# Reordering of work inside a slot on the vector and tensor engines (layer-norm statistics, row maxima, score matmuls)

A Trainium2 kernel in raw Bass, reviewed for correctness before it was run.

## The reference

~~~python
import numpy as np
import jax
import jax.numpy as jnp
def _softmax(x, axis=-1):
    return jax.nn.softmax(x, axis=axis)
def _gelu(x):
    return jax.nn.gelu(x, approximate=True)
def _silu(x):
    return jax.nn.silu(x)
def _sigmoid(x):
    return jax.nn.sigmoid(x)
def _layernorm(x, axis=-1, eps=1e-05):
    m = jnp.mean(x, axis=axis, keepdims=True)
    v = jnp.var(x, axis=axis, keepdims=True)
    return (x - m) / jnp.sqrt(v + eps)
def _scatter_add(tgt, idx, src, axis=0):
    return tgt.at[idx].add(src)
def _segment_sum(src, seg, n):
    return jax.ops.segment_sum(src, seg, n)
kernel_name = 'mk_prb_d1_jaxref_r4_faa65b'
def setup_inputs(seed: int=0):
    np.random.seed(seed)
    _w = jnp.asarray
    def _L0_attn_setup():
        import jax, jax.numpy as jnp
        import numpy as np
        B, T = (4, 512)
        D_MODEL = 256
        N_HEADS = 8
        HEAD_DIM = 64
        KV_LRANK = 64
        def _orthogonalize_per_head(w):
            chunks = w.reshape(N_HEADS, HEAD_DIM, D_MODEL)
            def ns(m):
                A = m @ m.T
                Bm = 1.5 * jnp.eye(HEAD_DIM, dtype=m.dtype) - 0.5 * A
                return Bm @ m
            return jax.vmap(ns)(chunks).reshape(w.shape)
        key = jax.random.key(seed)
        ks = jax.random.split(key, 6)
        def lin(k, out_dim, in_dim):
            bound = 1.0 / np.sqrt(in_dim)
            return jax.random.uniform(k, (out_dim, in_dim), jnp.float32, -bound, bound)
        Wq = _orthogonalize_per_head(lin(ks[0], N_HEADS * HEAD_DIM, D_MODEL))
        return {'x': jax.random.normal(ks[1], (B, T, D_MODEL), jnp.float32), 'Wq': Wq, 'Wkv_down': lin(ks[2], KV_LRANK, D_MODEL), 'Wk_up': lin(ks[3], N_HEADS * HEAD_DIM, KV_LRANK), 'Wv_up': lin(ks[4], N_HEADS * HEAD_DIM, KV_LRANK), 'Wo': lin(ks[5], D_MODEL, N_HEADS * HEAD_DIM)}
    _L0_attn_in = _L0_attn_setup()
    def _L0_ffn_setup():
        import jax, jax.numpy as jnp
        import numpy as np
        BLOCK = 16
        _GRID = jnp.array([0.0, 0.5, 1.0, 1.5, 2.0, 3.0, 4.0, 6.0], dtype=jnp.float32)
        _MID = jnp.array([0.25, 0.75, 1.25, 1.75, 2.5, 3.5, 5.0], dtype=jnp.float32)
        def fp4_quant_dequant(x):
            shape = x.shape
            xb = x.reshape(shape[:-1] + (shape[-1] // BLOCK, BLOCK))
            scale = jnp.max(jnp.abs(xb), axis=-1, keepdims=True) / 6.0
            scale = jnp.maximum(scale, jnp.float32(1e-12))
            xn = xb / scale
            idx = jnp.searchsorted(_MID, jnp.abs(xn))
            q = _GRID[idx] * jnp.sign(xn) * scale
            return q.reshape(shape)
        def fp4_linear(x, w):
            xq = fp4_quant_dequant(x)
            wq = fp4_quant_dequant(w)
            return jnp.einsum('bsk,nk->bsn', xq, wq)
        key = jax.random.key(seed)
        k1, k2, k3, k4 = jax.random.split(key, 4)
        H, I = (256, 704)
        x = jax.random.normal(k1, (4, 1024, H), dtype=jnp.float32)
        w_gate = jax.random.normal(k2, (I, H), dtype=jnp.float32) * 0.02
        w_up = jax.random.normal(k3, (I, H), dtype=jnp.float32) * 0.02
        w_down = jax.random.normal(k4, (H, I), dtype=jnp.float32) * 0.02
        return {'x': x, 'w_gate': w_gate, 'w_up': w_up, 'w_down': w_down}
    _L0_ffn_in = _L0_ffn_setup()
    _d = {'L0_attn_x': _L0_attn_in['x'], 'L0_attn_Wq': _L0_attn_in['Wq'], 'L0_attn_Wkv_down': _L0_attn_in['Wkv_down'], 'L0_attn_Wk_up': _L0_attn_in['Wk_up'], 'L0_attn_Wv_up': _L0_attn_in['Wv_up'], 'L0_attn_Wo': _L0_attn_in['Wo'], 'L0_ffn_w_gate': _L0_ffn_in['w_gate'], 'L0_ffn_w_up': _L0_ffn_in['w_up'], 'L0_ffn_w_down': _L0_ffn_in['w_down']}
    _x0 = _d['L0_attn_x']
    _d['L0_attn_x'] = jax.random.normal(jax.random.fold_in(jax.random.key(seed), 1), (16, 512, 256), dtype=_x0.dtype)
    del _x0
    return _d
def reference(L0_attn_x, L0_attn_Wq, L0_attn_Wkv_down, L0_attn_Wk_up, L0_attn_Wv_up, L0_attn_Wo, L0_ffn_w_gate, L0_ffn_w_up, L0_ffn_w_down):
    def _L0_attn_ref(x, Wq, Wkv_down, Wk_up, Wv_up, Wo):
        import jax, jax.numpy as jnp
        import numpy as np
        B, T = (4, 512)
        D_MODEL = 256
        N_HEADS = 8
        HEAD_DIM = 64
        KV_LRANK = 64
        def _orthogonalize_per_head(w):
            chunks = w.reshape(N_HEADS, HEAD_DIM, D_MODEL)
            def ns(m):
                A = m @ m.T
                Bm = 1.5 * jnp.eye(HEAD_DIM, dtype=m.dtype) - 0.5 * A
                return Bm @ m
            return jax.vmap(ns)(chunks).reshape(w.shape)
        b, t, _ = x.shape
        q = (x @ Wq.T).reshape(b, t, N_HEADS, HEAD_DIM)
        kv_latent = x @ Wkv_down.T
        k = (kv_latent @ Wk_up.T).reshape(b, t, N_HEADS, HEAD_DIM)
        v = (kv_latent @ Wv_up.T).reshape(b, t, N_HEADS, HEAD_DIM)
        scale = HEAD_DIM ** (-0.5)
        scores = jnp.einsum('bqhd,bkhd->bhqk', q, k) * scale
        attn = jax.nn.softmax(scores, axis=-1)
        out = jnp.einsum('bhqk,bkhd->bqhd', attn, v)
        out = out.reshape(b, t, N_HEADS * HEAD_DIM)
        return out @ Wo.T
    def _L0_ffn_ref(x, w_gate, w_up, w_down):
        import jax, jax.numpy as jnp
        import numpy as np
        BLOCK = 16
        _GRID = jnp.array([0.0, 0.5, 1.0, 1.5, 2.0, 3.0, 4.0, 6.0], dtype=jnp.float32)
        _MID = jnp.array([0.25, 0.75, 1.25, 1.75, 2.5, 3.5, 5.0], dtype=jnp.float32)
        def fp4_quant_dequant(x):
            shape = x.shape
            xb = x.reshape(shape[:-1] + (shape[-1] // BLOCK, BLOCK))
            scale = jnp.max(jnp.abs(xb), axis=-1, keepdims=True) / 6.0
            scale = jnp.maximum(scale, jnp.float32(1e-12))
            xn = xb / scale
            idx = jnp.searchsorted(_MID, jnp.abs(xn))
            q = _GRID[idx] * jnp.sign(xn) * scale
            return q.reshape(shape)
        def fp4_linear(x, w):
            xq = fp4_quant_dequant(x)
            wq = fp4_quant_dequant(w)
            return jnp.einsum('bsk,nk->bsn', xq, wq)
        gate = fp4_linear(x, w_gate)
        y = fp4_linear(x, w_up)
        h = jax.nn.silu(gate) * y
        return fp4_linear(h, w_down)
    x = L0_attn_x
    xn = _layernorm(x, axis=-1)
    x = x + _L0_attn_ref(xn, L0_attn_Wq, L0_attn_Wkv_down, L0_attn_Wk_up, L0_attn_Wv_up, L0_attn_Wo) + _L0_ffn_ref(xn, L0_ffn_w_gate, L0_ffn_w_up, L0_ffn_w_down)
    return x
_drawn_inputs = setup_inputs
def setup_inputs(seed=0):
    import zlib
    import numpy as np
    out = dict(_drawn_inputs(seed))
    spreads = {}
    factors = {'L0_attn_Wq': 7.928,
     'L0_attn_Wkv_down': 6.075,
     'L0_attn_Wk_up': 7.83,
     'L0_attn_Wv_up': 5.112,
     'L0_attn_Wo': 5.029,
     'L0_ffn_w_gate': 8.0,
     'L0_ffn_w_up': 8.0,
     'L0_ffn_w_down': 8.0}
    for name, (base, spread) in spreads.items():
        noise = np.random.default_rng([zlib.crc32(name.encode()), seed]).standard_normal(out[name].shape)
        drawn = base * np.exp(spread * noise) if base else spread * noise
        out[name] = jnp.asarray(drawn.astype(out[name].dtype))
    for name, factor in factors.items():
        out[name] = (out[name] * factor).astype(out[name].dtype)
    return out
~~~

## The kernel before

This version passed the check below.

Parts that the change does not touch are left out, as marked.

~~~python
from contextlib import ExitStack
import concourse.bass as bass
from concourse import mybir
ALU = mybir.AluOpType
ACT = mybir.ActivationFunctionType
AX = mybir.AxisListType
F32 = mybir.dt.float32
F32R = mybir.dt.float32r
U32 = mybir.dt.uint32
P = 128
BLOCK = 16
EXPONENT = 0x7F800000
MAGIC = 1.5 * 2.0 ** 22
LEAST_SCALE = 1e-12
SHRINK = 1.0 + 2.0 ** -22
LN_EPS = 1e-5
SCALE_STEPS = 4
ROUND_STEPS = 3
class At:
    def __init__(self, c, k=0, i=None):
        self.c, self.k, self.i = c, k, i
    def plus(self, d):
# ... lines 23 to 27 left out
    def value(self):
        return self.c if self.i is None else self.i * self.k + self.c
    def n(self, per=1, add=0):
        return self.times(per, add).value()
    def any(self, per=1, add=0):
        return self.i is not None or self.c * per + add > 0
    def within(self, n):
        return self.i is not None or 0 <= self.c < n
def transformer_layer(nc, x, Wq, Wkv_down, Wk_up, Wv_up, Wo, w_gate, w_up, w_down, out):
    B, T, D = x.shape
    R = Wkv_down.shape[0]
    HD = Wq.shape[0]
    DH = 64
    H = HD // DH
    I = w_gate.shape[0]
    PAIRS = H // 2
    QH = 4
    CH = T // P
    KD = D // P
    HALF = I // 2
    IB = [(a, min(P, HALF - a)) for a in range(0, HALF, P)]
    NB = len(IB)
    SLOTS = B * H
    assert R == DH == 64 and H == 2 * CH and T == 512 and KD == 2 and HALF % BLOCK == 0 and NB == 3
    assert B % 2 == 0 and B >= 6
    with ExitStack() as ctx:
        def sb(name, shape, dt=F32):
            return ctx.enter_context(nc.sbuf_tensor(name, shape, dt))
        def sem(name):
            return ctx.enter_context(nc.semaphore(name))
# ... lines 58 to 69 left out
        with nc.sbuf_tensor("weights_in", [P, 3 * CH * T], F32) as stage:
# ... lines 71 to 85 left out
        NBH, NBX = HALF // BLOCK, D // BLOCK
# ... lines 87 to 107 left out
        inv_rows = nc.dram_tensor("inv_rows", (2, T), F32).ap()
        aflat = acc[:, :, :, :].rearrange("p a b c -> p (a b c)")
        NR = -(-I // P)
# ... lines 111 to 123 left out
        def psum(name):
            return ctx.enter_context(nc.psum_tensor(name, [P, 512], F32))
# ... lines 126 to 223 left out
        LEAD = [At(c) for c in range(-H - 1, 0)]
        TAIL = [At(SLOTS + c) for c in range(6)]
# ... lines 226 to 262 left out
        EARLY = list(early_jobs())
        JOBS = EARLY + list(late_jobs())
        WBANKS = [st[0], st[1], po, m0]
        LOWS = [sum(job[5] is not None for job in JOBS[:n]) for n in range(len(JOBS) + 1)]
# ... lines 267 to 273 left out
        WQUANT = []
# ... lines 275 to 280 left out
        def _(sp):
            def load_x(s, c):
                if s.i is None and s.c == 1 and c == 0:
                    sp.wait_ge(w_psum, len(EARLY))
                if s.i is None and s.c >= 2:
                    sp.wait_ge(down_taken, s.plus(-2).n(H, 2 * c + 1))
                sp.dma_start(x_in[:, s.c % 2, c, :], x[s.value(), c * P:(c + 1) * P, :]).then_inc(x_loaded[s.c % 2][c], 16)
# ... lines 288 to 304 left out
            def slot(t):
                u = t.plus(-2)
                if u.within(SLOTS):
                    sp.wait_ge(raw_done, u.n(1, 1))
                    sp.dma_start(den[:, u.c % 2, :], raw[R:R + 1, u.c % 2, :]).then_inc(den_moved, 16)
                u = t.plus(1)
                if u.within(SLOTS):
# ... lines 312 to 314 left out
                if u.within(SLOTS):
                    sp.wait_ge(inv_done, u.n(1, 1))
                    sp.dma_start(inv_rows[u.c % 2].rearrange("(p j) -> p j", p=32), inv_den[:, u.c % 2, :]).then_inc(inv_stored, 16)
                m = wov_half(t.plus(-1))
                if m is not None:
# ... lines 320 to 324 left out
                s = t.plus(-3).over(H).plus(2)
                if t.c % 2 and s.plus(-1).within(B - 1):
                    load_x(s, (t.c - 3) % H // 2)
                if u.within(SLOTS):
                    sp.wait_ge(inv_stored, u.n(16, 16))
                    sp.dma_start(inv_b[:, u.c % 2, :], inv_rows[u.c % 2:u.c % 2 + 1, :].broadcast_to([R, T])).then_inc(inv_spread, 16)
            lead_slots(slot)
# ... lines 332 to 336 left out
        def _(pool):
# ... lines 338 to 345 left out
            def times_blocks(dst, src, per_block):
                rows, cols = src.shape
                return pool.tensor_tensor(blocks(dst), blocks(src),
                                          per_block.unsqueeze(2).broadcast_to([rows, cols // BLOCK, BLOCK]), ALU.mult)
            def weight_norm(q):
                w, rows, cols = WQUANT[q]
# ... lines 352 to 354 left out
                times_blocks(w_set(q)[0:rows, 0:cols], w[0:rows, :], w_small[q % 4][0:rows, 3, 0:cols // BLOCK]).then_inc(w_norm_done, 1)
            def weights(t, half):
                for q in lead_work(t)[0][half:half + 1]:
                    w, rows, cols = WQUANT[q]
# ... lines 359 to 363 left out
                    pool.wait_ge(w_round, ROUND_STEPS * (q + 1))
                    pool.tensor_tensor(ratio, ratio, hid[0:rows, q % 2, 0:cols], ALU.subtract).then_inc(w_grid, 1)
                    pool.wait_ge(w_grid, q + 1)
                    times_blocks(w[0:rows, :], ratio, w_small[q % 4][0:rows, 1, 0:cols // BLOCK]).then_inc(wq_done, 1)
            def probs_low(t, kc):
                if t.within(SLOTS):
                    pool.wait_ge(exp_done, t.n(CH, kc + 1))
                    if t.any(CH, kc + 1 - CH):
                        pool.wait_ge(pv_done, t.n(CH, kc + 1 - CH))
                    pool.tensor_tensor(probs_lo[:, kc, :], probs[:, kc, :], probs_hi[:, kc, :].bitcast(F32),
                                       ALU.subtract).then_inc(p_lo_pool, 1)
            def slot(t):
                u = t.plus(-3)
                if u.within(SLOTS):
                    v, m = u.c % 2, u.over(2)
                    pool.wait_ge(inv_spread, u.n(16, 16))
                    if m.any():
                        pool.wait_ge(on_hi_done, m.n())
                    if m.any():
                        pool.wait_ge(on_lo_done, m.n())
                    if v and t.within(SLOTS):
                        pool.wait_ge(p_lo_pool, t.n(CH - 1))
                    elif v:
                        pool.wait_ge(p_lo_pool, SLOTS * (CH - 1))
                        if t.c > SLOTS:
                            pool.wait_ge(hq_done, SLOTS)
                            pool.wait_ge(on_done, u.n())
                    pool.tensor_tensor(on[v * R:(v + 1) * R, :], raw[0:R, v, :], inv_b[:, v, :], ALU.mult).then_inc(on_done, 1)
                    if v:
                        pool.wait_ge(on_done, u.n(1, 1))
                w = t.plus(-1)
                if w.within(SLOTS):
                    pool.wait_ge(h_round, w.n(ROUND_STEPS, ROUND_STEPS))
                    if w.any(1, -1):
                        pool.wait_ge(ht_psum, w.n(1, -1))
                    pool.tensor_tensor(h_norm[:, :], h_norm[:, :], hid[:, w.c % 2, :], ALU.subtract).then_inc(h_grid, 1)
                    pool.wait_ge(h_grid, w.n(1, 1))
                    times_blocks(hq[:, w.c % 2, 0:HALF], h_norm[:, :], h_small[:, w.c % 2, 1, :]).then_inc(hq_done, 1)
                n = norm_chunk(w)
                if n is not None:
                    pool.wait_ge(x_round, n.n(ROUND_STEPS, ROUND_STEPS))
                    if n.any(1, -1):
                        pool.wait_ge(xt_psum, n.n(1, -1))
                    pool.tensor_tensor(x_norm[:, :], x_norm[:, :], xq[:, n.c % 2, :], ALU.subtract).then_inc(x_grid, 1)
                    pool.wait_ge(x_grid, n.n(1, 1))
                    times_blocks(xq[:, n.c % 2, :], x_norm[:, :], x_small[:, n.c % 2, 1, :]).then_inc(xq_done, 1)
                n = norm_chunk(t)
                if n is not None:
                    pool.wait_ge(stats_step, n.n(4, 4))
                    pool.tensor_tensor(rstd[:, n.c % 2, 1:2], rstd[:, n.c % 2, 0:1], minus_half[:, :],
                                       ALU.pow).then_inc(rstd_step, 1)
                if t.i is None and t.c < 0:
                    weights(t, 0)
                probs_low(t, 0)
                if t.within(SLOTS):
                    if t.any():
                        pool.wait_ge(hq_done, t.n())
                    pool.wait_ge(h_scales, t.n(SCALE_STEPS, SCALE_STEPS))
                    times_blocks(h_norm[:, :], hid[:, t.c % 2, :], h_small[:, t.c % 2, 3, :]).then_inc(h_norm_done, 1)
                probs_low(t, 1)
                if n is not None:
                    if n.any():
                        pool.wait_ge(xq_done, n.n())
                    pool.wait_ge(x_scales, n.n(SCALE_STEPS, SCALE_STEPS))
                    times_blocks(x_norm[:, :], xn[:, n.c % 2, :], x_small[:, n.c % 2, 3, :]).then_inc(x_norm_done, 1)
                if t.i is None and t.c < 0:
                    weights(t, 1)
                probs_low(t, 2)
                if u.within(SLOTS) and u.c % 2:
                    m = u.over(2)
                    pool.wait_ge(on_hi_done, m.n(1, 1))
                    if m.over(PAIRS).any(2):
                        pool.wait_ge(wov_psum, m.over(PAIRS).n(2))
                    pool.tensor_tensor(on_lo[:, m.c % PAIRS, :], on[:, :], on_hi[:, m.c % PAIRS, :].bitcast(F32),
                                       ALU.subtract).then_inc(on_lo_done, 1)
            lead_slots(slot)
            all_slots(pool, slot)
        @block.scalar
        def _(act):
# ... lines 443 to 447 left out
            def slot(t):
                def exp(kc):
                    if t.within(SLOTS):
                        act.wait_ge(st_psum, t.n(CH, kc + 1))
                        if t.any(CH, kc + 1 - CH):
                            act.wait_ge(pv_done, t.n(CH, kc + 1 - CH))
                        act.activation(probs_hi[:, kc, :], st[kc % 2][:, :], ACT.Exp).then_inc(exp_hi_done, 1)
                        if kc == CH - 1 and t.any():
                            act.wait_ge(p_lo_dve, t.n())
                        elif kc < CH - 1 and t.any(CH - 1, kc + 2 - CH):
                            act.wait_ge(p_lo_pool, t.n(CH - 1, kc + 2 - CH))
                        act.activation(probs[:, kc, :], st[kc % 2][:, :], ACT.Exp).then_inc(exp_done, 1)
                if t.within(SLOTS):
                    act.wait_ge(gate_psum, t.n(1, 1))
                    if t.any(1, -1):
                        act.wait_ge(h_grid, t.n(1, -1))
                    act.activation(hid[:, t.c % 2, :], m0[:, 0:HALF], ACT.Tanh, scale=0.5).then_inc(tanh_done, 1)
                u = t.plus(1)
                if u.within(SLOTS):
                    act.wait_ge(mt_psum, u.n(1, 1))
                    if u.over(2).any(16):
                        act.wait_ge(neg_placed[u.c % 2], u.over(2).n(16))
                    act.activation(neg_max[:, u.c % 2, :], m2[0:CH, 0:P], ACT.Copy, scale=-1.0).then_inc(neg_done, 1)
                u = t.plus(-2)
                if u.within(SLOTS):
                    act.wait_ge(ht_psum, u.n(1, 1))
                    act.activation(ht_hi[:, u.c % 2, :, :], m2[:, 0:NB * P].rearrange("p (k q) -> p k q", k=NB),
                                   ACT.Copy).then_inc(ht_hi_done, 1)
                exp(0)
                exp(1)
                u = t.plus(-1)
                if u.within(SLOTS):
                    act.wait_ge(pv_done, u.n(CH, CH))
                    if u.any(1, -1):
                        act.wait_ge(on_done, u.n(1, -1))
                    act.activation(raw[:, u.c % 2, :], po[:, :], ACT.Copy).then_inc(raw_done, 1)
# ... lines 484 to 486 left out
                if s is not None:
                    act.wait_ge(lat_psum, s.n(1, 1))
                    act.activation(lat[:, s.c % 2, :], m1[:, :], ACT.Copy).then_inc(lat_hi_done, 1)
                    act.activation(lat1[0:R, s.c % 2, :], m1[0:R, :], ACT.Copy).then_inc(lat_hi_done, 1)
                m = q_pair(t)
                if m is not None:
                    act.wait_ge(q_psum, m.n(1, 1))
                    if m.any(2 * CH, -2 * CH):
                        act.wait_ge(st_psum, m.n(2 * CH, -2 * CH))
                    for u in range(2):
                        for v in range(2):
                            act.activation(q_hi[v * R:(v + 1) * R, 2 * m.c % QH + u, :], m1[u * R:(u + 1) * R, :],
                                           ACT.Copy).then_inc(q_hi_done, 1)
                n = next_chunk(t)
                if n is not None:
                    c, b = n.c % CH, n.over(CH).c % 2
                    act.wait_ge(xt_psum, n.n(1, 1))
                    act.activation(xt_hi[:, b, :, c * P:(c + 1) * P], m2[:, :].rearrange("p (k q) -> p k q", k=2 * KD),
                                   ACT.Copy).then_inc(xt_hi_done, 1)
                s = ltok_seq(t)
                if s is not None:
                    act.wait_ge(ltok_psum, s.n(1, 1))
                    act.activation(lat_tok[:, s.c % 2, :, 0:R], m2[:, :].rearrange("p (c r) -> p c r", c=CH)[:, :, 0:R],
                                   ACT.Copy).then_inc(ltok_part, 1)
                u = t.plus(-3)
                if u.within(SLOTS) and u.c % 2:
                    m = u.over(2)
                    act.wait_ge(on_done, u.n(1, 1))
                    if m.over(PAIRS).any(2):
                        act.wait_ge(wov_psum, m.over(PAIRS).n(2))
                    act.activation(on_hi[:, m.c % PAIRS, :], on[:, :], ACT.Copy).then_inc(on_hi_done, 1)
# ... lines 518 to 522 left out
        def _(dve):
            def scales(src, small, step, done):
                rows, cols = src.shape
                b = src.rearrange("p (b e) -> p b e", e=BLOCK)
                least = 2 * LEAST_SCALE if step is h_scales else LEAST_SCALE
                dve.tensor_reduce(small[:, 0, :], b, AX.X, ALU.max, apply_absolute_value=True).then_inc(step, 1)
                dve.wait_ge(step, done.n(SCALE_STEPS, 1))
                dve.tensor_scalar(small[:, 2, :], small[:, 0, :], SHRINK / 6.0, SHRINK * least, ALU.mult, ALU.max).then_inc(step, 1)
                dve.tensor_scalar(small[:, 1, :], small[:, 0, :], 1.0 / 6.0, least, ALU.mult, ALU.max).then_inc(step, 1)
                dve.wait_ge(step, done.n(SCALE_STEPS, 2))
                dve.reciprocal(small[:, 3, :], small[:, 2, :]).then_inc(step, 1)
            def to_grid(a, e, step, done):
                dve.tensor_scalar(e.bitcast(U32), a.bitcast(U32), EXPONENT, None, ALU.bitwise_and).then_inc(step, 1)
                dve.wait_ge(step, done.n(ROUND_STEPS, 1))
                dve.tensor_scalar(e, e, 1.0, MAGIC, ALU.max, ALU.mult).then_inc(step, 1)
                dve.wait_ge(step, done.n(ROUND_STEPS, 2))
                dve.tensor_tensor(a, a, e, ALU.add).then_inc(step, 1)
            def jobs(numbers):
                for n in numbers:
                    _, _, rows, cols, hi, lo, factor = JOBS[n]
                    if lo is not None:
                        dve.wait_ge(w_hi_done, n + 1)
                        dve.scalar_tensor_tensor(lo, WBANKS[n % 4][0:rows, 0:cols], factor, hi.bitcast(F32),
                                                 ALU.mult, ALU.subtract).then_inc(w_lo_done, 1)
            def max_rows(t, qc):
                u = t.plus(2)
                if u.within(SLOTS):
                    dve.wait_ge(mx_psum, u.n(CH, qc + 1))
                    dve.tensor_reduce(row_max[:, u.c % 2, qc:qc + 1], mx[qc % 2][:, :], AX.X, ALU.max).then_inc(mx_taken, 1)
            def weight_scales(q):
                w, rows, cols = WQUANT[q]
                if q in (0, NR, 2 * NR):
                    dve.wait_ge(f_loaded[q // NR], 16 * (2 if q < 2 * NR else 1))
                if q >= 4:
                    dve.wait_ge(wq_done, q - 3)
                scales(w[0:rows, :], w_small[q % 4][0:rows, :, 0:cols // BLOCK], w_scales, At(q))
            def weights(t, half):
                for q in lead_work(t)[0][half:half + 1]:
                    w, rows, cols = WQUANT[q]
                    for a in range(q + 2 if q else 0, min(q + 3, len(WQUANT))):
                        weight_scales(a)
                    dve.wait_ge(w_norm_done, q + 1)
                    if q >= 2:
                        dve.wait_ge(w_grid, q - 1)
                    to_grid(w_set(q)[0:rows, 0:cols], hid[0:rows, q % 2, 0:cols], w_round, At(q))
            def slot(t):
                n = norm_chunk(t)
                if n is not None:
                    s, c, b = n.over(CH), n.c % CH, n.c % 2
                    chunk = x_in[:, s.c % 2, c, :]
                    dve.wait_ge(x_loaded[s.c % 2][c], s.over(2).n(16, 16))
                    dve.bn_stats(stats[:, b, :], chunk).then_inc(stats_step, 1)
                    dve.wait_ge(stats_step, n.n(4, 1))
                    dve.memset(rstd[:, b, 0:1], LN_EPS).then_inc(stats_step, 1)
                    dve.bn_aggr(mean_var[:, b, :], stats[:, b, :]).then_inc(stats_step, 1)
                    dve.wait_ge(stats_step, n.n(4, 3))
                    dve.tensor_tensor(rstd[:, b, 0:1], mean_var[:, b, 1:2], rstd[:, b, 0:1], ALU.add).then_inc(stats_step, 1)
                if t.i is None and t.c < 0:
                    weights(t, 0)
                if t.within(SLOTS):
                    h = hid[:, t.c % 2, :]
                    dve.wait_ge(tanh_done, t.n(1, 1))
                    dve.scalar_tensor_tensor(h, h, 1.0, m0[:, 0:HALF], ALU.add, ALU.mult).then_inc(silu_done, 1)
                    dve.wait_ge(up_psum, t.n(1, 1))
                    dve.wait_ge(silu_done, t.n(1, 1))
                    dve.tensor_tensor(h, h, m1[:, 0:HALF], ALU.mult).then_inc(hid_done, 1)
                max_rows(t, 0)
                u = t.plus(-2)
                if u.within(SLOTS):
                    dve.wait_ge(ht_hi_done, u.n(1, 1))
                    dve.tensor_tensor(ht_lo[:, u.c % 2, :, :], m2[:, 0:NB * P].rearrange("p (k q) -> p k q", k=NB),
                                      ht_hi[:, u.c % 2, :, :].bitcast(F32), ALU.subtract).then_inc(ht_lo_done, 1)
                max_rows(t, 1)
                if u.within(SLOTS):
                    dve.wait_ge(den_moved, u.n(16, 16))
                    if u.any(16, -16):
                        dve.wait_ge(inv_stored, u.n(16, -16))
                    dve.reciprocal(inv_den[:, u.c % 2, :], den[:, u.c % 2, :]).then_inc(inv_done, 1)
                if t.within(SLOTS):
                    dve.wait_ge(hid_done, t.n(1, 1))
                    if t.any(1, -1):
                        dve.wait_ge(hq_done, t.n(1, -1))
                    scales(h, h_small[:, t.c % 2, :, :], h_scales, t)
                max_rows(t, 2)
                max_rows(t, 3)
                if u.within(SLOTS):
                    s, c, j = u.over(H), u.c % H // 2, u.c % 2
                    a = acc[:, s.c % 2, c, :]
                    dve.wait_ge(down_psum, u.n(1, 1))
                    if j:
                        dve.wait_ge(down_taken, u.n())
                        before = a
                    else:
                        if s.over(2).any(16):
                            dve.wait_ge(out_stored[s.c % 2][c // 2], s.over(2).n(16))
                        before = x_in[:, s.c % 2, c, :]
                    dve.tensor_tensor(a, m0[:, 0:D], before, ALU.add).then_inc(down_taken, 1)
                if n is not None:
                    dve.wait_ge(rstd_step, n.n(1, 1))
                    if n.any(1, -1):
                        dve.wait_ge(xt_psum, n.n(1, -1))
                    dve.tensor_scalar(xn[:, b, :], chunk, mean_var[:, b, 0:1], rstd[:, b, 1:2],
                                      ALU.subtract, ALU.mult).then_inc(xn_done, 1)
                    dve.wait_ge(xn_done, n.n(1, 1))
                    if n.any(1, -1):
                        dve.wait_ge(xq_done, n.n(1, -1))
                    scales(xn[:, b, :], x_small[:, b, :, :], x_scales, n)
                if t.within(SLOTS):
                    dve.wait_ge(h_norm_done, t.n(1, 1))
                    to_grid(h_norm[:, :], hid[:, t.c % 2, :], h_round, t)
                s = lat_seq(t)
                if s is not None:
                    dve.wait_ge(lat_hi_done, s.n(2, 1))
                    low = lat[R:P, s.c % 2, :]
                    dve.tensor_tensor(low, m1[R:P, :], low.bitcast(F32), ALU.subtract).then_inc(lat_lo_done, 1)
                m = q_pair(t)
                if m is not None:
                    for v in range(2):
                        h = 2 * m.c % QH + v
                        dve.wait_ge(q_hi_done, m.n(4, 2 * v + 2))
                        dve.tensor_tensor(q_lo[0:R, h, :], m1[v * R:(v + 1) * R, :], q_hi[v * R:(v + 1) * R, h, :].bitcast(F32),
                                          ALU.subtract).then_inc(q_lo_done, 1)
                if t.i is None and t.c < 0:
                    weights(t, 1)
                m = wov_half(t)
                if m is not None:
                    s, j = m.over(2), m.c % 2
                    a = acc[:, s.c % 2, 2 * j:2 * j + 2, :].rearrange("p c d -> p (c d)")
                    dve.wait_ge(wov_psum, m.n(1, 1))
                    dve.wait_ge(down_taken, s.n(H, H))
                    dve.tensor_tensor(a, m0[:, :], a, ALU.add).then_inc(out_done, 1)
                m = next_chunk(t)
                if m is not None:
                    c, v = m.c % CH, m.over(CH).c % 2
                    dve.wait_ge(xt_hi_done, m.n(1, 1))
                    dve.tensor_tensor(xt_lo[:, v, :, c * P:(c + 1) * P], m2[:, :].rearrange("p (k q) -> p k q", k=2 * KD),
                                      xt_hi[:, v, :, c * P:(c + 1) * P].bitcast(F32), ALU.subtract).then_inc(xt_lo_done, 1)
                s = ltok_seq(t)
                if s is not None:
                    dve.wait_ge(ltok_part, s.n(1, 1))
                    dve.tensor_copy(lat_tok_lo[:, s.c % 2, :, :],
                                    m2[:, :].rearrange("p (c r) -> p c r", c=CH)[:, :, R:P]).then_inc(ltok_done, 1)
                if t.within(SLOTS):
                    kc = CH - 1
                    dve.wait_ge(exp_done, t.n(CH, CH))
                    dve.tensor_tensor(probs_lo[:, kc, :], probs[:, kc, :], probs_hi[:, kc, :].bitcast(F32),
                                      ALU.subtract).then_inc(p_lo_dve, 1)
                if n is not None:
                    dve.wait_ge(x_norm_done, n.n(1, 1))
                    to_grid(x_norm[:, :], xq[:, n.c % 2, :], x_round, n)
            dve.memset(lat1[R:R + 1, :, :].bitcast(F32), 1.0).then_inc(ones_ready, 1)
            dve.memset(hq[:, :, HALF:NB * P], 0.0).then_inc(ones_ready, 1)
            dve.memset(lat_tok[:, :, :, R:P].bitcast(F32), 1.0).then_inc(ones_ready, 1)
            dve.memset(wd_hi[:, :, NB - 1, :].bitcast(F32), 0.0).then_inc(ones_ready, 1)
            dve.memset(wd_lo[:, :, NB - 1, :].bitcast(F32), 0.0).then_inc(ones_ready, 1)
            for t in LEAD:
                js = lead_work(t)[1]
# ... lines 680 to 683 left out
        def _(pe):
# ... lines 685 to 689 left out
            QUANTS = {}
# ... lines 691 to 735 left out
            def m1_free(t):
# ... lines 737 to 742 left out
                elif t.within(SLOTS):
                    pe.wait_ge(hid_done, t.n(1, 1))
            def m2_free(t):
                if next_chunk(t) is not None:
# ... lines 747 to 751 left out
                elif t.plus(-2).within(SLOTS):
                    pe.wait_ge(ht_hi_done, t.n(1, -1))
                    pe.wait_ge(ht_lo_done, t.n(1, -1))
                elif t.plus(1).within(SLOTS):
                    pe.wait_ge(neg_done, t.n(1, 2))
            def query_scores(t, qc):
                u = t.plus(2)
                if u.within(SLOTS):
                    s, m = u.over(H), u.over(2)
                    if qc == 0:
                        pe.wait_ge(q_hi_done, m.n(4, 2 * (u.c % 2) + 2))
                        pe.wait_ge(lat_hi_done, s.n(2, 2))
                        pe.wait_ge(lat_lo_done, s.n(1, 1))
                    if u.any(CH, qc - 1):
                        pe.wait_ge(mx_taken, u.n(CH, qc - 1))
                    pe.matmul(mx[qc % 2][:, :], q_hi[:, u.c % QH, qc * P:(qc + 1) * P], lat[:, s.c % 2, :],
                              start=True, stop=True).then_inc(mx_psum, 1)
            def turn_hidden(t):
                u = t.plus(-2)
                if u.within(SLOTS):
                    if t.plus(1).within(SLOTS):
                        pe.wait_ge(neg_done, t.n(1, 2))
                    else:
                        m2_free(t.plus(-1))
                    pe.wait_ge(hq_done, u.n(1, 1))
                    for k in range(NB):
                        last = pe.transpose(m2[:, k * P:(k + 1) * P], hq[:, u.c % 2, k * P:(k + 1) * P], ident[:, :])
                    last.then_inc(ht_psum, 1)
            def key_scores(t, kc):
                if t.within(SLOTS):
                    s, h = t.over(H), t.c % QH
                    if kc == 0:
                        pe.wait_ge(q_lo_done, t.n(1, 1))
                        pe.wait_ge(neg_placed[t.c % 2], t.over(2).n(16, 16))
                    if t.any(CH, kc - 1):
                        pe.wait_ge(exp_done, t.n(CH, kc - 1))
                    keys = slice(kc * P, (kc + 1) * P)
                    pe.matmul(st[kc % 2][:, :], lat[:, s.c % 2, keys], q_hi[:, h, :], start=True, stop=False)
                    pe.matmul(st[kc % 2][:, :], lat1[:, s.c % 2, keys], q_lo[:, h, :], start=False, stop=True).then_inc(st_psum, 1)
            def weigh(t, n):
                u, kc = (t.plus(-1), n + 2) if n < 2 else (t, n - 2)
                if u.within(SLOTS):
                    s = u.over(H)
                    if kc == 0:
                        if u.any():
                            pe.wait_ge(raw_done, u.n())
                        pe.wait_ge(ltok_done, s.n(1, 1))
                    pe.wait_ge(exp_done, u.n(CH, kc + 1))
                    pe.matmul(po[:, :], lat_tok[:, s.c % 2, kc, :], probs_hi[:, kc, :], start=(kc == 0), stop=False)
                    pe.matmul(po[0:R, :], lat_tok_lo[:, s.c % 2, kc, :], probs_hi[:, kc, :], start=False, stop=False)
                    if kc < CH - 1:
                        pe.wait_ge(p_lo_pool, u.n(CH - 1, kc + 1))
                    else:
                        pe.wait_ge(p_lo_dve, u.n(1, 1))
                    pe.matmul(po[:, :], lat_tok[:, s.c % 2, kc, :], probs_lo[:, kc, :],
                              start=False, stop=(kc == CH - 1)).then_inc(pv_done, 1)
            def slot(t):
                if t.within(SLOTS):
                    s, c, j = t.over(H), t.c % H // 2, t.c % 2
                    b, tok = s.c % 2, slice(c * P, (c + 1) * P)
                    if wov_half(t.plus(-1)) is not None:
                        pe.wait_ge(out_done, wov_half(t.plus(-1)).n(1, 1))
                    if t.any(1, -2):
                        pe.wait_ge(down_taken, t.n(1, -2))
                    for dst, off, done in ((m0, 0, gate_psum), (m1, I, up_psum)):
                        if off:
                            m1_free(t.plus(-1))
                        cols = slice(off + j * HALF, off + (j + 1) * HALF)
                        limbs(dst[:, 0:HALF], [(xt_hi[:, b, KD + k, tok], xt_lo[:, b, KD + k, tok], wgu_hi[:, k, cols],
                                                wgu_lo[:, k, cols]) for k in range(KD)]).then_inc(done, 1)
                u = t.plus(1)
                if u.within(SLOTS):
                    m2_free(t.plus(-1))
                    pe.wait_ge(mx_taken, u.n(CH, CH))
                    pe.transpose(m2[0:CH, 0:P], row_max[:, u.c % 2, :], ident[:, :]).then_inc(mt_psum, 1)
                query_scores(t, 0)
                query_scores(t, 1)
                key_scores(t, 0)
                turn_hidden(t)
                weigh(t, 0)
                key_scores(t, 1)
                weigh(t, 1)
                query_scores(t, 2)
                query_scores(t, 3)
                u = t.plus(-2)
                if u.within(SLOTS):
                    if t.within(SLOTS):
                        pe.wait_ge(silu_done, t.n(1, 1))
                    else:
                        if u.any():
                            pe.wait_ge(down_taken, u.n())
                    pe.wait_ge(ht_lo_done, u.n(1, 1))
                    b, j = u.c % 2, u.c % 2
                    limbs(m0[:, 0:D], [(ht_hi[:, b, k, :], ht_lo[:, b, k, :], wd_hi[:, j, k, :], wd_lo[:, j, k, :])
                                       for k in range(NB)]).then_inc(down_psum, 1)
                key_scores(t, 2)
                key_scores(t, 3)
                s = lat_seq(t)
                if s is not None or q_pair(t) is not None:
                    if t.within(SLOTS):
                        pe.wait_ge(hid_done, t.n(1, 1))
                    else:
                        m1_free(t.plus(-1))
                        m1_free(t.plus(-2))
                if s is not None:
                    b = s.c % 2
                    pe.wait_ge(xt_lo_done, s.n(CH, CH))
                    limbs(m1[:, :], [(wl_hi[:, k, :], wl_lo[:, k, :], xt_hi[:, b, k, :], xt_lo[:, b, k, :])
                                     for k in range(KD)]).then_inc(lat_psum, 1)
                m = q_pair(t)
                if m is not None:
                    b, cols = m.over(PAIRS).c % 2, slice(m.c % PAIRS * P, (m.c % PAIRS + 1) * P)
                    limbs(m1[:, :], [(wqk_hi[:, k, cols], wqk_lo[:, k, cols], xt_hi[:, b, k, :], xt_lo[:, b, k, :])
                                     for k in range(KD)]).then_inc(q_psum, 1)
                weigh(t, 2)
                m = wov_half(t)
                if m is not None:
                    if t.within(SLOTS):
                        pe.wait_ge(down_taken, t.n(1, -1))
                    else:
                        pe.wait_ge(down_taken, SLOTS)
                    if m.any():
                        pe.wait_ge(out_done, m.n())
                    s = m.over(2)
                    pe.wait_ge(on_hi_done, s.n(PAIRS, PAIRS))
                    pe.wait_ge(on_lo_done, s.n(PAIRS, PAIRS))
                    for c in range(2):
                        tok = slice((2 * (m.c % 2) + c) * P, (2 * (m.c % 2) + c + 1) * P)
                        last = limbs(m0[:, c * D:(c + 1) * D], [(on_hi[:, p, tok], on_lo[:, p, tok], wov_hi[:, p, :], wov_lo[:, p, :])
                                                                for p in range(PAIRS)])
                    last.then_inc(wov_psum, 1)
                n = next_chunk(t)
                s = ltok_seq(t)
                if n is not None or s is not None:
                    if t.plus(-2).within(SLOTS):
                        pe.wait_ge(ht_hi_done, t.n(1, -1))
                        pe.wait_ge(ht_lo_done, t.n(1, -1))
                    elif t.plus(1).within(SLOTS):
                        pe.wait_ge(neg_done, t.n(1, 2))
                    else:
                        m2_free(t.plus(-1))
                        m2_free(t.plus(-2))
                if n is not None:
                    pe.wait_ge(xn_done, n.n(1, 1))
                    pe.wait_ge(xq_done, n.n(1, 1))
                    for v, src in enumerate((xn, xq)):
                        for k in range(KD):
                            last = pe.transpose(m2[:, (v * KD + k) * P:(v * KD + k + 1) * P],
                                                src[:, n.c % 2, k * P:(k + 1) * P], ident[:, :])
                    last.then_inc(xt_psum, 1)
                if s is not None:
                    pe.wait_ge(lat_lo_done, s.n(1, 1))
                    for c in range(CH):
                        last = pe.transpose(m2[:, c * P:(c + 1) * P], lat[:, s.c % 2, c * P:(c + 1) * P].bitcast(F32), ident[:, :])
                    last.then_inc(ltok_psum, 1)
                weigh(t, 3)
# ... lines 908 to 916 left out
_INS = ['L0_attn_x', 'L0_attn_Wq', 'L0_attn_Wkv_down', 'L0_attn_Wk_up', 'L0_attn_Wv_up', 'L0_attn_Wo',
        'L0_ffn_w_gate', 'L0_ffn_w_up', 'L0_ffn_w_down']
def kernel(**inputs):
# ... lines 920 to 925 left out
    for name in _INS:
        a = _np.ascontiguousarray(inputs[name])
        arrays[f"in_{name}_dram"] = a
        args.append(nc.dram_tensor(f"in_{name}_dram", a.shape, _mybir.dt.from_np(a.dtype), kind="ExternalInput").ap())
    shape = inputs['L0_attn_x'].shape
    out = nc.dram_tensor("out_dram", shape, _mybir.dt.float32, kind="ExternalOutput").ap()
# ... lines 932 to 934 left out
~~~

## The change

The change rearranges the software-pipelined slot so that the feed-forward chain starts sooner. On the vector engine the layer-norm statistics of the next chunk move behind the SiLU, hidden-limb, reciprocal and block-scale work, and the second row-max reduction moves ahead of the hidden low limb. On the tensor engine the down projection is issued before the fourth query-score matmul. The arithmetic and all semaphore counts stay the same; only the program order within each engine's slot changes.

~~~diff
--- before.py
+++ after.py
@@ -566,8 +566,34 @@
                         dve.wait_ge(w_grid, q - 1)
                     to_grid(w_set(q)[0:rows, 0:cols], hid[0:rows, q % 2, 0:cols], w_round, At(q))
             def slot(t):
                 n = norm_chunk(t)
+                if t.i is None and t.c < 0:
+                    weights(t, 0)
+                if t.within(SLOTS):
+                    h = hid[:, t.c % 2, :]
+                    dve.wait_ge(tanh_done, t.n(1, 1))
+                    dve.scalar_tensor_tensor(h, h, 1.0, m0[:, 0:HALF], ALU.add, ALU.mult).then_inc(silu_done, 1)
+                    dve.wait_ge(up_psum, t.n(1, 1))
+                    dve.wait_ge(silu_done, t.n(1, 1))
+                    dve.tensor_tensor(h, h, m1[:, 0:HALF], ALU.mult).then_inc(hid_done, 1)
+                max_rows(t, 0)
+                max_rows(t, 1)
+                u = t.plus(-2)
+                if u.within(SLOTS):
+                    dve.wait_ge(ht_hi_done, u.n(1, 1))
+                    dve.tensor_tensor(ht_lo[:, u.c % 2, :, :], m2[:, 0:NB * P].rearrange("p (k q) -> p k q", k=NB),
+                                      ht_hi[:, u.c % 2, :, :].bitcast(F32), ALU.subtract).then_inc(ht_lo_done, 1)
+                if u.within(SLOTS):
+                    dve.wait_ge(den_moved, u.n(16, 16))
+                    if u.any(16, -16):
+                        dve.wait_ge(inv_stored, u.n(16, -16))
+                    dve.reciprocal(inv_den[:, u.c % 2, :], den[:, u.c % 2, :]).then_inc(inv_done, 1)
+                if t.within(SLOTS):
+                    dve.wait_ge(hid_done, t.n(1, 1))
+                    if t.any(1, -1):
+                        dve.wait_ge(hq_done, t.n(1, -1))
+                    scales(h, h_small[:, t.c % 2, :, :], h_scales, t)
                 if n is not None:
                     s, c, b = n.over(CH), n.c % CH, n.c % 2
                     chunk = x_in[:, s.c % 2, c, :]
                     dve.wait_ge(x_loaded[s.c % 2][c], s.over(2).n(16, 16))
@@ -576,34 +602,8 @@
                     dve.memset(rstd[:, b, 0:1], LN_EPS).then_inc(stats_step, 1)
                     dve.bn_aggr(mean_var[:, b, :], stats[:, b, :]).then_inc(stats_step, 1)
                     dve.wait_ge(stats_step, n.n(4, 3))
                     dve.tensor_tensor(rstd[:, b, 0:1], mean_var[:, b, 1:2], rstd[:, b, 0:1], ALU.add).then_inc(stats_step, 1)
-                if t.i is None and t.c < 0:
-                    weights(t, 0)
-                if t.within(SLOTS):
-                    h = hid[:, t.c % 2, :]
-                    dve.wait_ge(tanh_done, t.n(1, 1))
-                    dve.scalar_tensor_tensor(h, h, 1.0, m0[:, 0:HALF], ALU.add, ALU.mult).then_inc(silu_done, 1)
-                    dve.wait_ge(up_psum, t.n(1, 1))
-                    dve.wait_ge(silu_done, t.n(1, 1))
-                    dve.tensor_tensor(h, h, m1[:, 0:HALF], ALU.mult).then_inc(hid_done, 1)
-                max_rows(t, 0)
-                u = t.plus(-2)
-                if u.within(SLOTS):
-                    dve.wait_ge(ht_hi_done, u.n(1, 1))
-                    dve.tensor_tensor(ht_lo[:, u.c % 2, :, :], m2[:, 0:NB * P].rearrange("p (k q) -> p k q", k=NB),
-                                      ht_hi[:, u.c % 2, :, :].bitcast(F32), ALU.subtract).then_inc(ht_lo_done, 1)
-                max_rows(t, 1)
-                if u.within(SLOTS):
-                    dve.wait_ge(den_moved, u.n(16, 16))
-                    if u.any(16, -16):
-                        dve.wait_ge(inv_stored, u.n(16, -16))
-                    dve.reciprocal(inv_den[:, u.c % 2, :], den[:, u.c % 2, :]).then_inc(inv_done, 1)
-                if t.within(SLOTS):
-                    dve.wait_ge(hid_done, t.n(1, 1))
-                    if t.any(1, -1):
-                        dve.wait_ge(hq_done, t.n(1, -1))
-                    scales(h, h_small[:, t.c % 2, :, :], h_scales, t)
                 max_rows(t, 2)
                 max_rows(t, 3)
                 if u.within(SLOTS):
                     s, c, j = u.over(H), u.c % H // 2, u.c % 2
@@ -831,9 +831,8 @@
                 weigh(t, 0)
                 key_scores(t, 1)
                 weigh(t, 1)
                 query_scores(t, 2)
-                query_scores(t, 3)
                 u = t.plus(-2)
                 if u.within(SLOTS):
                     if t.within(SLOTS):
                         pe.wait_ge(silu_done, t.n(1, 1))
@@ -843,8 +842,9 @@
                     pe.wait_ge(ht_lo_done, u.n(1, 1))
                     b, j = u.c % 2, u.c % 2
                     limbs(m0[:, 0:D], [(ht_hi[:, b, k, :], ht_lo[:, b, k, :], wd_hi[:, j, k, :], wd_lo[:, j, k, :])
                                        for k in range(NB)]).then_inc(down_psum, 1)
+                query_scores(t, 3)
                 key_scores(t, 2)
                 key_scores(t, 3)
                 s = lat_seq(t)
                 if s is not None or q_pair(t) is not None:
~~~

## The check

The check is the build for the chip, then a run in the instruction-level simulator with its race detector on. The run must end, and the outputs must be finite and agree with the reference within bounds. The ways it can end:

A. it passes
B. a data race: two accesses to the same memory (SBUF, PSUM or DRAM) that nothing orders, a PSUM bank conflict among them
C. a semaphore race: a wait that different increments can meet, or an increment or clear that is not ordered with a wait and can change what the wait sees
D. deadlock or hang: instructions wait on each other for ever, whether the build finds the cycle, the simulator stops, or the run times out
E. NaN or inf turns up in an output or on the way
F. wrong values: finite, but they differ from the reference by more than the check allows
G. a read of memory that was never written or still holds another tile's data, or an access out of bounds
H. the build refuses the kernel: no space, an operand or instruction that the hardware rules do not allow, or a check of the builder such as low-precision accumulation
I. the chip stops the program with an error

## The review, before the run

No increment or wait value changes, so the review is about program order against the other engines, in steady slots and in the lead slots.

**PE order.** The down limbs now precede `query_scores(t, 3)`.
- The limbs wait on `silu_done` and `ht_lo_done`. DVE issues both before `max_rows(t, 2)`.
- `query_scores(t, 3)` waits for `mx_taken` 4u+2, which `max_rows(t, 1)` supplies earlier still.
- DVE takes `max_rows(t, 3)` before it waits on `down_psum`, and PE reaches both without any DVE work that comes after `ht_lo`. Safe.
- In `m0`, gate is read by tanh and SiLU, and `silu_done` then guards the down write.
- The `mx` banks alternate under `mx_taken`. No new bank conflict.

**DVE `max_rows(t, 1)` before `ht_lo`.** PE issues `query_scores(t, 1)` before `turn_hidden(t)`, so it needs nothing from `ht_lo` of this slot. Safe.

**Python names.** `b` and `chunk` are set in the moved block and used in the later `xn` block. The down block rebinds only `s, c, j, a` and `before`. Safe.

**Stats buffers.** `stats`, `mean_var` and `rstd` keep their waits on `stats_step`, `rstd_step` and `xn_done`. `x_loaded` is only awaited later. Safe.

**Steady slots, Pool.** Pool waits for `stats_step` 4n+4 before `probs_low(t, 0)`. Before the statistics DVE now needs:
- `tanh_done`, `up_psum`, `mx_psum` and `ht_hi_done`;
- `den_moved`, `inv_stored`, and `hq_done` up to slot t-2.

None of these needs Pool work that follows the `pow` in slot t. Safe, though it delays Pool.

**Lead slots.** `weights(t, 0)` on DVE used to follow the statistics and now precedes them. Pool keeps the old order: `pool.wait_ge(stats_step, n.n(4, 4))` and the `pow`, then `weights(t, 0)`.

DVE `weights` contains `dve.wait_ge(w_norm_done, q + 1)`. `w_norm_done` comes only from `weight_norm`. Neither the visible `slot` nor `probs_low` calls that function, so the call must sit in the omitted lines of Pool's `weights`.

For q > 0 the norm is probably issued one tile ahead, by the previous call, as DVE's scales run two ahead. For q = 0 there is no previous call. DVE makes scales 0, 1 and 2 inside its own `weights`, and Pool can normalise tile 0 only inside its own `weights`, after the `pow`.

The question is whether the slot with q = 0 also has a norm chunk.
- **Quantisation tiles.** `NR` is 6, giving 6 gate and 6 up tiles. Down has 256 rows and 704 columns and must fit `hid`'s 352 columns, giving 4. That is 16 tiles at no more than two per slot, so at least 8 of the 9 slots -9..-1. Tile 0 is in slot -9 or -8.
- **Norm chunks.** `query_scores` for head 0 runs in slot -2, ahead of `q_pair` in PE order, so `q_pair` 0 is at -3 or earlier. The latent shares `m1` with it and cannot share its slot, so it is at -4.
- The latent needs all four transposed chunks, so the last transpose is at -5 or earlier. `xq` is finished by Pool one slot after its norm, so the last norm is at -6 or earlier.
- Four chunks must then fill -9, -8, -7 and -6 exactly.

Either candidate slot therefore has a norm chunk. If it is -9, DVE stops at `w_norm_done >= 1`. Pool stops at `stats_step >= 4`, and DVE's four increments now stand behind its own wait. If it is -8, the same happens with `stats_step >= 8` while the count is 4. No other engine increments either semaphore.

This is the unsatisfiable set of semaphore waits that the Trainium skill's page "Debugging Trainium Hangs" names as a cause of kernel hangs. It happens before any output is stored, so no wrong value can come first.

**Least trust:** DVE's `weights(t, 0)` ahead of the statistics, against Pool's unchanged order. The remaining doubt is in the omitted `lead_work`, `norm_chunk` and the body of Pool's `weights`.

Chances: A 9%, B 3%, C 2%, D 83%, E 0.5%, F 1%, G 0.5%, H 0.5%, I 0.5%.

Forecast: D.

## The result

The version deadlocked.

~~~text
DeadlockException: Deadlock detected!
simulate(): machine quiescent with 35 timeline(s) still parked — deadlock:
  core 0 I-2434: parked on SemWait { wait: SyncWait { sync_type: semaphore, id: 131, ant_name: Some("xt_psum"), wait_mode: sem_ge_imm, wait_value: Some(1), wait_reg: None }, receive_overhead_ns: 8 }
  core 0 I-2436: parked on DeviceAcquire { device: Engine { engine: Activation, component: WAIT_STAGE }, role: OTHER, parts: DeviceParts { mask: 65535, mode: 0 } }
  core 0 I-2438: parked on DeviceAcquire { device: Engine { engine: Activation, component: WAIT_STAGE }, role: OTHER, parts: DeviceParts { mask: 65535, mode: 0 } }
  core 0 I-2440: parked on DeviceAcquire { device: Engine { engine: Activation, component: WAIT_STAGE }, role: OTHER, parts: DeviceParts { mask: 65535, mode: 0 } }
  core 0 I-2442: parked on DeviceAcquire { device: Engine { engine: Activation, component: WAIT_STAGE }, role: OTHER, parts: DeviceParts { mask: 65535, mode: 0 } }
  core 0 I-2444: parked on DeviceAcquire { device: Engine { engine: Activation, component: WAIT_STAGE }, role: OTHER, parts: DeviceParts { mask: 65535, mode: 0 } }
  core 0 I-2446: parked on DeviceAcquire { device: Engine { engine: Activation, component: WAIT_STAGE }, role: OTHER, parts: DeviceParts { mask: 65535, mode: 0 } }
  core 0 I-2448: parked on DeviceAcquire { device: Engine { engine: Activation, component: WAIT_STAGE }, role: OTHER, parts: DeviceParts { mask: 65535, mode: 0 } }
  core 0 I-2450: parked on DeviceAcquire { device: Engine { engine: Activation, component: WAIT_STAGE }, role: OTHER, parts: DeviceParts { mask: 65535, mode: 0 } }
  core 0 I-2458: parked on DeviceAcquire { device: Engine { engine: Activation, component: ISSUE_QUEUE }, role: OTHER, parts: DeviceParts { mask: 65535, mode: 0 } }
  core 0 I-4595: parked on SemWait { wait: SyncWait { sync_type: semaphore, id: 116, ant_name: Some("w_norm_done"), wait_mode: sem_ge_imm, wait_value: Some(1), wait_reg: None }, receive_overhead_ns: 7 }
  core 0 I-4597: parked on DeviceAcquire { device: Engine { engine: DVE, component: WAIT_STAGE }, role: OTHER, parts: DeviceParts { mask: 65535, mode: 0 } }
  core 0 I-4599: parked on DeviceAcquire { device: Engine { engine: DVE, component: WAIT_STAGE }, role: OTHER, parts: DeviceParts { mask: 65535, mode: 0 } }
  core 0 I-4601: parked on DeviceAcquire { device: Engine { engine: DVE, component: WAIT_STAGE }, role: OTHER, parts: DeviceParts { mask: 65535, mode: 0 } }
  core 0 I-4603: parked on DeviceAcquire { de
~~~

## The repair

A later version passed the same check. Against the failing version:

~~~diff
--- before.py
+++ after.py
@@ -561,20 +561,18 @@
                     w, rows, cols = WQUANT[q]
                     for a in range(q + 2 if q else 0, min(q + 3, len(WQUANT))):
                         weight_scales(a)
                     dve.wait_ge(w_norm_done, q + 1)
                     if q >= 2:
                         dve.wait_ge(w_grid, q - 1)
                     to_grid(w_set(q)[0:rows, 0:cols], hid[0:rows, q % 2, 0:cols], w_round, At(q))
             def slot(t):
                 n = norm_chunk(t)
-                if t.i is None and t.c < 0:
-                    weights(t, 0)
                 if t.within(SLOTS):
                     h = hid[:, t.c % 2, :]
                     dve.wait_ge(tanh_done, t.n(1, 1))
                     dve.scalar_tensor_tensor(h, h, 1.0, m0[:, 0:HALF], ALU.add, ALU.mult).then_inc(silu_done, 1)
                     dve.wait_ge(up_psum, t.n(1, 1))
                     dve.wait_ge(silu_done, t.n(1, 1))
                     dve.tensor_tensor(h, h, m1[:, 0:HALF], ALU.mult).then_inc(hid_done, 1)
                 max_rows(t, 0)
                 max_rows(t, 1)
@@ -597,18 +595,20 @@
                     s, c, b = n.over(CH), n.c % CH, n.c % 2
                     chunk = x_in[:, s.c % 2, c, :]
                     dve.wait_ge(x_loaded[s.c % 2][c], s.over(2).n(16, 16))
                     dve.bn_stats(stats[:, b, :], chunk).then_inc(stats_step, 1)
                     dve.wait_ge(stats_step, n.n(4, 1))
                     dve.memset(rstd[:, b, 0:1], LN_EPS).then_inc(stats_step, 1)
                     dve.bn_aggr(mean_var[:, b, :], stats[:, b, :]).then_inc(stats_step, 1)
                     dve.wait_ge(stats_step, n.n(4, 3))
                     dve.tensor_tensor(rstd[:, b, 0:1], mean_var[:, b, 1:2], rstd[:, b, 0:1], ALU.add).then_inc(stats_step, 1)
+                if t.i is None and t.c < 0:
+                    weights(t, 0)
                 max_rows(t, 2)
                 max_rows(t, 3)
                 if u.within(SLOTS):
                     s, c, j = u.over(H), u.c % H // 2, u.c % 2
                     a = acc[:, s.c % 2, c, :]
                     dve.wait_ge(down_psum, u.n(1, 1))
                     if j:
                         dve.wait_ge(down_taken, u.n())
                         before = a
@@ -826,30 +826,30 @@
                     pe.transpose(m2[0:CH, 0:P], row_max[:, u.c % 2, :], ident[:, :]).then_inc(mt_psum, 1)
                 query_scores(t, 0)
                 query_scores(t, 1)
                 key_scores(t, 0)
                 turn_hidden(t)
                 weigh(t, 0)
                 key_scores(t, 1)
                 weigh(t, 1)
                 query_scores(t, 2)
+                query_scores(t, 3)
                 u = t.plus(-2)
                 if u.within(SLOTS):
                     if t.within(SLOTS):
                         pe.wait_ge(silu_done, t.n(1, 1))
                     else:
                         if u.any():
                             pe.wait_ge(down_taken, u.n())
                     pe.wait_ge(ht_lo_done, u.n(1, 1))
                     b, j = u.c % 2, u.c % 2
                     limbs(m0[:, 0:D], [(ht_hi[:, b, k, :], ht_lo[:, b, k, :], wd_hi[:, j, k, :], wd_lo[:, j, k, :])
                                        for k in range(NB)]).then_inc(down_psum, 1)
-                query_scores(t, 3)
                 key_scores(t, 2)
                 key_scores(t, 3)
                 s = lat_seq(t)
                 if s is not None or q_pair(t) is not None:
                     if t.within(SLOTS):
                         pe.wait_ge(hid_done, t.n(1, 1))
                     else:
                         m1_free(t.plus(-1))
                         m1_free(t.plus(-2))
~~~

## Which parts matter

Each of these was run through the same check:

- only the part of the repair at lines 570 to 571 (from `if t.i is None and t.c < 0:`) of the failing version: failed with a data race ("RaceCondition: Single-core race (core 0) / READ(weights_in) without proper synchronization with prior op WRITE(weights_in) that updates gate_loaded to 16, but this READ only waited on gate_loaded >= 0. The prior op is SDMA packets on HWDGE queue of SP (qSPDynamicHW) engines 0,1,2,3,4,5,6,7,8,9,10,11,12,13,14,15 (#1 on engine 0). / Prior Instruction I-53 :  SP DMACopy out=[dt.float32@weights_in_set:[[6144, 128], [256, 5], [1, 256]]] in=[dt.float32@in_L0_ffn_w_gate_dram_set:[[256, 128], [32768, 5], [1, 256]]] queue=qSPDynamicHW mode=Copy oob_is_err=True cc")
- the repair without its part at lines 606 to 606 (from `max_rows(t, 2)`) of the failing version: failed with a data race ("RaceCondition: Single-core race (core 0) / READ(weights_in) without proper synchronization with prior op WRITE(weights_in) that updates gate_loaded to 16, but this READ only waited on gate_loaded >= 0. The prior op is SDMA packets on HWDGE queue of SP (qSPDynamicHW) engines 0,1,2,3,4,5,6,7,8,9,10,11,12,13,14,15 (#1 on engine 0). / Prior Instruction I-53 :  SP DMACopy out=[dt.float32@weights_in_set:[[6144, 128], [256, 5], [1, 256]]] in=[dt.float32@in_L0_ffn_w_gate_dram_set:[[256, 128], [32768, 5], [1, 256]]] queue=qSPDynamicHW mode=Copy oob_is_err=True cc")
- the repair without its part at lines 846 to 846 (from `query_scores(t, 3)`) of the failing version: failed with a data race ("PsumBankConflict: PSUM bank conflict (core 0): DVE READ(mx1) and the earlier PE WRITE(mx1) both use PSUM bank 1, partitions 0-31, and nothing orders them: the earlier instruction is PE instruction #83 and engine DVE is only synchronized with PE instructions through #82. Two engines may not access one 2048-byte PSUM bank within the same 32-partition quadrant at the same time, reads included and whether or not their bytes overlap (here partitions 0-127 on PE and 0-127 on DVE): the bank is one single-ported RAM per partition and the hardware does not arbitr")
- only the part of the repair at lines 606 to 606 (from `max_rows(t, 2)`) of the failing version: deadlocked, as before
- only the part of the repair at lines 835 to 835 (from `u = t.plus(-2)`) of the failing version: deadlocked, as before
- only the part of the repair at lines 846 to 846 (from `query_scores(t, 3)`) of the failing version: deadlocked, as before

## Why

The fault is the new place of `weights(t, 0)` in the vector engine's `slot`, in a lead slot that also has a norm chunk.

**Code order.**
- In the failing DVE `slot`, the call `weights(t, 0)` comes first. Inside it stands `dve.wait_ge(w_norm_done, q + 1)`.
- The layer-norm statistics come later in the same `slot`. `bn_stats`, `memset`, `bn_aggr` and the add each do `.then_inc(stats_step, 1)`.
- In Pool's unchanged `slot`, `pool.wait_ge(stats_step, n.n(4, 4))` and the `pow` come first, and `weights(t, 0)` comes after them.
- `w_norm_done` is incremented by `times_blocks(...)` in Pool's `weight_norm`. The visible code after that definition does not call it, so the call for tile 0 sits in the lines left out of Pool's `weights`.

**Who waits for whom.** DVE waits for `w_norm_done`, whose first increment stands in Pool's program behind the `stats_step` wait. Pool's wait needs four increments per chunk, and DVE has them behind its own wait. Neither can move.

**The message.** DVE is parked on `w_norm_done` with `wait_value: Some(1)`. Since the value is `q + 1`, this is tile q = 0. Its scales come first: `range(q + 2 if q else 0, min(q + 3, len(WQUANT)))` gives 0, 1 and 2 for q = 0, and none of them needs `w_norm_done`. For q = 0 there is also no earlier call in which Pool could have normalised the tile.

The scalar engine is parked on `xt_psum` at 1. That comes from `act.wait_ge(xt_psum, n.n(1, 1))` with n = 0, so chunk 0 was never transposed. PE transposes a chunk only after `xn_done` and `xq_done`, which follow the statistics. This waiter is downstream. The printed entries on `WAIT_STAGE` and `ISSUE_QUEUE` belong to the scalar and vector engines and are queued behind these two waits.

In the version before, DVE made the statistics first and called `weights(t, 0)` after, in the same order as Pool.

**The repair.** The lines that matter are the removal at 570 to 571 and the insertion at 606. Together they put DVE's `weights(t, 0)` behind the four `stats_step` increments. This cures the cycle, because both engines again meet the two handshakes in the same order. The later start of the statistics in steady slots, and `max_rows(t, 1)` ahead of `ht_lo`, remain in the version that passed.

**What the part runs show.**
- Each half of the weights move is a different program when taken alone. With only 570 to 571, or with the repair lacking 606, DVE never calls `weights(t, 0)`. `weight_scales(0)`, which holds the wait on `f_loaded[0]`, then goes with it. That fits the race on `weights_in` with `gate_loaded >= 0`.
- With only 606, the early call is still there, and the deadlock remains.
- Only 835 doubles `query_scores(t, 3)` and only 846 drops it, and the deadlock remains in both. It therefore does not need that line in its new place.
- The repair without 846 issues `query_scores(t, 3)` twice per slot. The bank conflict on `mx1` belongs to that duplicate and says nothing about the move itself.

**Not settled.** The weights move alone, with `query_scores(t, 3)` left after the down projection, is not run. The waits shown suggest that it would be enough. The printed message is cut before any Pool line, so Pool's parked wait is read from the code. Which lead slot holds tile 0 depends on `lead_work`, which is left out.

## On a chip

Yes, the kernel would hang on a chip, because the vector engine and Pool each run their own instruction stream in order and neither increment can be reached. The Trainium skill's page "Debugging Trainium Hangs" lists an unsatisfiable set of semaphore waits among the causes of kernel hangs. No chip run is shown.

## The review in hindsight

The review was right in the letter and in the cause. The deciding step was to set the moved call against the engine that had not changed: "Pool keeps the old order: `pool.wait_ge(stats_step, n.n(4, 4))` and the `pow`, then `weights(t, 0)`." It then singled out q = 0, where DVE prepares scales 0, 1 and 2 by itself and no earlier call could have normalised the tile. The message's `w_norm_done` wait at 1 is exactly that tile.

The second useful step was to ask whether the slot with tile 0 also has a norm chunk, since without one the new order would be harmless there. It closed both candidate slots by counting, instead of relying on the omitted helpers. The printed message names no slot, but the scalar engine's wait on `xt_psum` at 1 points to -9: with tile 0 in -8, Pool would have finished `xq` of chunk 0 before it stopped, and PE could have transposed that chunk.

It called the move of `query_scores(t, 3)` safe. The runs neither confirm nor refute this: the repair puts that line back, the failing version holds the whole move but stops in a lead slot, and the part runs hold the move whole only beside that same deadlock or the race on `weights_in`, or else doubled, dropped or undone.

## What to carry to other kernels

When work is reordered inside one engine's program, list every pair of handshakes it shares with each other engine, and check that both programs still meet them in an order that can complete. Check the prologue slots separately: the first trip has no earlier trip that has already produced its input, so an order that is harmless later can close a cycle there. A move consists of a removal and an insertion, and a run of one half tests a program with work missing or doubled, not the move.
